# A change to a kernel

A Trainium2 kernel in raw Bass. Each change is traced through the code before it is run; then its result is given, and at the end why.

## The inputs

From the reference program:

~~~python
kernel_name = 'mk_adj_preln_d2_adj_r2_659172'
_drawn_inputs = setup_inputs
def setup_inputs(seed: int=0):
    np.random.seed(seed)
    _w = jnp.asarray
    def _rec_inputs():
        import jax
        import jax.numpy as jnp
        _gk = jax.random.key(seed)
        x = -0.0005207 + 1.001 * jax.random.normal(jax.random.fold_in(_gk, 1), (8192, 128), jnp.float32)
        _a = jax.random.bernoulli(jax.random.fold_in(_gk, 2), 0.00195312, (8192, 8192))
        _a = jnp.logical_or(_a, jnp.swapaxes(_a, -1, -2))
        _a = jnp.logical_or(_a, jnp.eye(8192, dtype=bool))
        _af = _a.astype(jnp.float32)
        adj = _af
        return (x, adj)
    x, adj = _rec_inputs()
    def _L0_gnn_setup():
        import jax, jax.numpy as jnp
        import numpy as np
        N = 4096
        D = 128
        ALPHA = 0.2
        NEG_INF = -9000000000000000.0
        key = jax.random.key(seed)
        k1, k2, k3, k4, k5, k6 = jax.random.split(key, 6)
        inputs = jax.random.normal(k1, (N, D), dtype=jnp.float32)
        adj = (jax.random.uniform(k2, (N, N)) < 32.0 / N).astype(jnp.float32)
        adj = jnp.maximum(adj, jnp.eye(N, dtype=jnp.float32))
        cmt_weight = jax.random.uniform(k3, (N, 1), dtype=jnp.float32)
        W = jax.random.normal(k4, (D, D), dtype=jnp.float32) * (1.0 / np.sqrt(D))
        a1 = jax.random.normal(k5, (D, 1), dtype=jnp.float32) * 0.1
        a2 = jax.random.normal(k6, (D, 1), dtype=jnp.float32) * 0.1
        return {'inputs': inputs, 'adj': adj, 'cmt_weight': cmt_weight, 'W': W, 'a1': a1, 'a2': a2}
    _L0_gnn_all = _L0_gnn_setup()
    _L0_gnn_in = {k: v for k, v in _L0_gnn_all.items() if k in ('cmt_weight', 'W', 'a1', 'a2')}
    del _L0_gnn_all
    def _L1_gnn_setup():
        import jax, jax.numpy as jnp
        import numpy as np
        N = 10000
        D = 128
        F = 128
        K = F // 8
        key = jax.random.key(seed)
        k1, k2, k3, k4, k5 = jax.random.split(key, 5)
        h = jax.random.normal(k1, (N, D), dtype=jnp.float32)
        adj = jax.random.uniform(k2, (N, N), dtype=jnp.float32)
        W1 = jax.random.normal(k3, (D, K), dtype=jnp.float32) * 0.05
        W2 = jax.random.normal(k4, (K, D, F), dtype=jnp.float32) * 0.05
        b = jax.random.normal(k5, (K, F), dtype=jnp.float32) * 0.05
        return {'h': h, 'adj': adj, 'W1': W1, 'W2': W2, 'b': b}
    _L1_gnn_all = _L1_gnn_setup()
    _L1_gnn_in = {k: v for k, v in _L1_gnn_all.items() if k in ('W1', 'W2', 'b')}
    del _L1_gnn_all
    return {'x': x, 'adj': adj, 'L0_gnn_cmt_weight': _L0_gnn_in['cmt_weight'], 'L0_gnn_W': _L0_gnn_in['W'], 'L0_gnn_a1': _L0_gnn_in['a1'], 'L0_gnn_a2': _L0_gnn_in['a2'], 'L1_gnn_W1': _L1_gnn_in['W1'], 'L1_gnn_W2': _L1_gnn_in['W2'], 'L1_gnn_b': _L1_gnn_in['b']}
def setup_inputs(seed=0):
    import zlib
    import numpy as np
    out = dict(_drawn_inputs(seed))
    spreads = {}
    factors = {'L0_gnn_a1': 6.427, 'L1_gnn_b': 6.357}
    for name, (base, spread) in spreads.items():
        noise = np.random.default_rng([zlib.crc32(name.encode()), seed]).standard_normal(out[name].shape)
        drawn = base * np.exp(spread * noise) if base else spread * noise
        out[name] = jnp.asarray(drawn.astype(out[name].dtype))
    for name, factor in factors.items():
        out[name] = (out[name] * factor).astype(out[name].dtype)
    return out
~~~

## The kernel

This version passes the check below. Parts that the changes do not touch are left out, as marked.

~~~python
from contextlib import ExitStack
import concourse.bass as bass
from concourse import mybir
FP32 = mybir.dt.float32
BF16 = mybir.dt.bfloat16
FP32R = mybir.dt.float32r
U8 = mybir.dt.uint8
U16 = mybir.dt.uint16
ALU = mybir.AluOpType
ACT = mybir.ActivationFunctionType
AX = mybir.AxisListType
EPS = 1e-5
SLOPE = 0.2
EDGE = 64.0
def build(nc, x, adj, W, a1, a2, W1, W2, b, out):
    N, D = x.shape
    K = W1.shape[1]
    P = 128
    T = 8
    BLK = P * T
    NB = N // BLK
    NT = NB * T
    C = T // 2
    HB = 512
    IT = NB // 2
    HT = T // 2
# ... lines 27 to 30 left out
    zrow_d = nc.dram_tensor("zrow_d", [NT, P], FP32).ap()
    maskT_d = nc.dram_tensor("maskT_d", [NB, NB, P, C * BLK], U16).ap()
    msg_d = nc.dram_tensor("msg_d", [P, NT, 2 * D], FP32R).ap()
    keep_d = nc.dram_tensor("keep_d", [P, NT, 2 * D], FP32).ap()
    credit_d = nc.dram_tensor("credit_d", [1, P], FP32).ap()
    ctx = ExitStack()
    with ctx:
        def sb(name, shape, dt=FP32):
            return ctx.enter_context(nc.sbuf_tensor(name, shape, dt))
        def bank(name):
            return ctx.enter_context(nc.psum_tensor(name, [P, HB], FP32))
        def sem(name):
            return ctx.enter_context(nc.semaphore(name))
        adj_sb = sb("adj_sb", [P, 4, HT * BLK])
# ... lines 45 to 47 left out
        msgs = nc.alloc_sbuf_tensor_at("msgs", [P, NT, 2, D], FP32R, offset=msgs_at)
        mask32 = sb("mask32", [P, 2, 2, BLK], FP32R)
# ... lines 50 to 52 left out
        ut = sb("ut", [P, T, D + 1])
# ... lines 54 to 64 left out
        keep = sb("keep", [P, 2, 2 * D])
        msg = sb("msg", [P, 2, 2 * D], FP32R)
        msg32 = sb("msg32", [P, D])
# ... lines 68 to 106 left out
        masks = adj_sb[:, :, :].rearrange("p s n -> p (s n)").bitcast(U8)\
# ... lines 108 to 114 left out
        ot_ps = [bank("ot_ps0"), bank("ot_ps1"), bank("ot_ps2")]
# ... lines 116 to 121 left out
        ROW = D + 1
        GROUPS = [(0, 3), (3, 6), (6, 8)]
        NODE = h_ps[:, D:D + K]
        BIAS = h_ps[:, D + K:D + K + D]
# ... lines 126 to 146 left out
        turned = sem("turned")
        evicted = sem("evicted")
        mt_stored = [sem("mt_stored0"), sem("mt_stored1")]
        p_ready = sem("p_ready")
        p_used = [sem(f"p_used{r}") for r in range(4)]
        ot_copied = sem("ot_copied")
        den_step = sem("den_step")
        den_read = sem("den_read")
        xt_in = sem("xt_in")
        u_read = sem("u_read")
        x1_step = sem("x1_step")
        mv_done = sem("mv_done")
        std_done = sem("std_done")
        rstd_done = sem("rstd_done")
        xn_done = sem("xn_done")
# ... lines 162 to 164 left out
        node_copied = sem("node_copied")
        hw_done = sem("hw_done")
        hw_scaled = [sem("hw_scaled0"), sem("hw_scaled1")]
        fold_step = sem("fold_step")
        prod_read = sem("prod_read")
        cut_step = sem("cut_step")
        kept = sem("kept")
        msg_out = [sem("msg_out0"), sem("msg_out1")]
        keep_out = [sem("keep_out0"), sem("keep_out1")]
        msgs_in = [sem(f"msgs_in{s}") for s in range(NB)]
        masks_in = [sem(f"masks_in{q}") for q in range(4)]
        keeps_in = sem("keeps_in")
        conv_dve = sem("conv_dve")
        conv_act = sem("conv_act")
        conv_used = [[sem(f"conv_used{r}{h}") for h in range(2)] for r in range(2)]
# ... lines 180 to 190 left out
        PERIOD = 7
        def on_dve(first, t, ib):
            return ib == 0 or (first and t < T * PERIOD and t % PERIOD in (1, 4))
        def dve_count(first, t, ib):
            return sum(on_dve(first, v, h) for v in range(NT) for h in range(2) if (v, h) <= (t, ib))
        def act_count(first, t, ib):
            return sum(not on_dve(first, v, h) for v in range(NT) for h in range(2) if (v, h) <= (t, ib))
        first_dve = dve_count(True, NT, 0)
        first_act = act_count(True, NT, 0)
        def ends_block(jg):
            return isinstance(jg, int) and jg == IT - 1
        def attention_loop(eng, turn, start_block=None, end_block=None, alone=False):
            def one_block(ib, finish, last):
                if start_block:
                    start_block(ib, last)
                if alone or not finish:
                    turn(ib * IT, ib, 0, finish, False)
                with eng.Fori(1 if alone or not finish else 0, IT - 1) as jg:
                    turn(ib * IT + jg, ib, jg, finish, False)
                turn(ib * IT + IT - 1, ib, IT - 1, finish, last)
                if end_block:
                    end_block(ib)
            one_block(0, False, False)
            with eng.Fori(0, NB - 2) as before:
                one_block(before + 1, True, False)
            one_block(NB - 1, True, True)
        @block.sync
        def _(sp):
            for i in range(NB):
                sp.dma_start(wh[:, i * T:(i + 1) * T, :], x_v[i]).then_inc(x_in, 16)
            sp.dma_start(w_sb[:, :], W).then_inc(par_in, 16)
            sp.dma_start(a12[:, 0:1], a1).then_inc(par_in, 16)
            sp.dma_start(a12[:, 1:2], a2).then_inc(par_in, 16)
            sp.dma_start(b_sb[:, :], b).then_inc(par_in, 16)
            sp.dma_start(wcat[:, K * D:K * D + K], W1).then_inc(par_in, 16)
            sp.dma_start(wcat[:, 0:K * D].rearrange("c (k f) -> c k f", f=D),
                         W2.rearrange("k c f -> c k f")).then_inc(w2_in, 16)
            def turn(i, ib, jg, finish, last):
                for p in range(2):
                    for h in range(2):
                        q = 2 * p + h
                        sp.wait_ge(adj_cast[q], i)
                        sp.dma_start(adj_sb[:, q, :].rearrange("p (t n) -> p t n", n=BLK),
                                     adj_v[bass.ds(ib, 1), :, h * HT:(h + 1) * HT,
                                           bass.ds((2 * jg + p) * BLK, BLK)].rearrange("i p t n -> (i p) t n"))\
                          .then_inc(adj_in[q], 16)
            attention_loop(sp, turn)
            for q in range(4):
                sp.wait_ge(adj_cast[q], NB * IT)
            for p in range(2):
                sp.wait_ge(mt_stored[p], 16 * 2 * IT)
            def load_messages(s):
                sp.dma_start(msgs[:, s * T:(s + 1) * T, :, :].rearrange("p n c f -> p (n c f)").bitcast(FP32),
                             msg_d[:, s * T:(s + 1) * T, :].rearrange("p n f -> p (n f)").bitcast(FP32))\
                  .then_inc(msgs_in[s], 16)
            def load_masks(ii, s):
                q = s % 4
                if isinstance(ii, int) and s >= 4:
                    sp.wait_ge(conv_dve, dve_count(True, (s - 3) * T - 1, 1))
                    sp.wait_ge(conv_act, act_count(True, (s - 3) * T - 1, 1))
                elif not isinstance(ii, int):
                    sp.wait_ge(conv_dve, first_dve + (ii - 1) * NT + (s - 3) * T)
                    sp.sem_inc(past_sp, 1)
                    sp.wait_ge(conv_act, first_act + (ii - 1) * NT + (s - 3) * T)
                    sp.sem_inc(past_sp, 1)
                sp.dma_start(masks_w[:, q, :, :],
                             maskT_d[s, bass.ds(2 * ii, 2), :, :].rearrange("i p w -> p i w"))\
                  .then_inc(masks_in[q], 16)
            def load_kept(ii):
                sp.wait_ge(out_ready, ii * 4 + 4)
                sp.dma_start(keeps[:, :, :], keep_d[:, bass.ds(2 * T * ii, 2 * T), :]).then_inc(keeps_in, 16)
            for s in range(4):
                load_masks(0, s)
            sp.wait_ge(turned, C * NB * NB)
            for p in range(2):
                sp.wait_ge(mt_stored[p], 16 * NB * IT)
            for r in range(4):
                sp.wait_ge(p_used[r], 4 * NB * IT)
            for s in range(NB):
                sp.wait_ge(kept, (s + 1) * T + 2)
                load_messages(s)
                if s >= 4:
                    load_masks(0, s)
            load_kept(0)
            with sp.Fori(0, NB // 2 - 1) as before:
                for s in range(NB):
                    load_masks(before + 1, s)
                load_kept(before + 1)
        @block.gpsimd
        def _(pool):
            pool.sem_inc(prod_read, 1)
            pool.sem_inc(kept, 1)
            pool.memset(ident[:, :], 0.0).then_inc(consts, 1)
            pool.memset(ident16[:, :], 0.0).then_inc(consts, 1)
# ... lines 285 to 292 left out
            for stored in (msg_out[1], keep_out[1]):
                pool.dma_start(credit_d, ones[0:1, :]).then_inc(stored, 16)
                pool.wait_ge(stored, 16)
            def confirm(p, count):
                pool.wait_ge(msg_out[p], 16 * count)
                pool.wait_ge(keep_out[p], 16 * count)
                pool.sem_inc(kept, 1)
            def finish_tile(p, u, m):
                confirm(1 - p, u + 1)
                for g in range(2):
                    pool.wait_ge(hw_scaled[g], 2 * m + 3)
                for r, n in enumerate((8, 4, 2)):
                    if r:
                        pool.wait_ge(fold_step, 3 * m + r)
                    pool.tensor_tensor(prod[:, 0:n, :], prod[:, 0:n, :], prod[:, n:2 * n, :], ALU.add)\
                        .then_inc(fold_step, 1)
                pool.wait_ge(fold_step, 3 * m + 3)
                pool.tensor_tensor(msg32[:, :], prod[:, 0, :], prod[:, 1, :], ALU.add).then_inc(prod_read, 1)
                high, low = msg[:, p, 0:D], msg[:, p, D:2 * D]
                pool.wait_ge(prod_read, m + 2)
                pool.sem_inc(past_pool, 1)
                pool.tensor_copy(high, msg32[:, :]).then_inc(cut_step, 1)
                pool.wait_ge(cut_step, 2 * m + 1)
                pool.tensor_tensor(low, msg32[:, :], high.bitcast(FP32), ALU.subtract).then_inc(cut_step, 1)
                pool.wait_ge(cut_step, 2 * m + 2)
                pool.sem_inc(past_pool, 1)
                pool.dma_start(msg_d[:, bass.ds(m, 1), :].bitcast(FP32), msg[:, p:p + 1, :].bitcast(FP32))\
                    .then_inc(msg_out[p], 16)
                pool.wait_ge(node_copied, 2 * m + 3)
                pool.wait_ge(xn_done, m + 1)
                pool.sem_inc(past_pool, 1)
                pool.dma_start(keep_d[:, bass.ds(m, 1), :], keep[:, p:p + 1, :]).then_inc(keep_out[p], 16)
            def load_z(ib):
                pool.dma_start(zbf[:, bass.ds((ib % 2) * BLK, BLK)],
                               zrow_d[bass.ds(ib * T, T), :].rearrange("t p -> (t p)").partition_broadcast(P))\
                    .then_inc(zb_in, 16)
            pool.wait_ge(z_stored, 16)
            load_z(0)
            def start_block(ib, last):
                if not last:
                    pool.wait_ge(zb_in, 16 * (ib + 1))
                    pool.wait_ge(p_ready, T * NB * ib)
                    load_z(ib + 1)
            def finish_block(ib):
                with pool.Fori(0, IT) as jg:
                    for p in range(2):
                        u = ib * IT + jg
                        finish_tile(p, u, 2 * u + p)
            start_block(0, False)
            with pool.Fori(0, NB - 2) as before:
                start_block(before + 1, False)
                finish_block(before)
            finish_block(NB - 2)
            finish_block(NB - 1)
            confirm(1, IT * NB + 1)
        @block.scalar
        def _(act):
            act.sem_inc(node_copied, 1)
            act.sem_inc(hw_scaled[0], 1)
            act.sem_inc(hw_scaled[1], 1)
            act.wait_ge(setup_pe, 2)
            act.activation(tr_sb[:, :], u_ps[:, 0:D], ACT.Copy).then_inc(setup_act, 1)
            act.activation(w1T, u_ps[0:K, D:2 * D], ACT.Copy).then_inc(setup_act, 1)
            act.wait_ge(setup_pe, 4)
            act.activation(wa[:, :], h_ps[:, 0:2], ACT.Copy).then_inc(setup_act, 1)
            act.activation(wcat[:, K * D + K:], h_ps[:, D:2 * D], ACT.Copy).then_inc(setup_act, 1)
            act.wait_ge(consts, 7)
            act.sem_inc(out_stored, 32)
            act.wait_ge(mv8_done, 1)
            act.activation(std8, mv8[:, :, 1], ACT.Sqrt, bias=eps[:, :]).then_inc(std8_done, 1)
            def project(i):
                for g in range(2):
                    act.wait_ge(xnT_done, 2 * i + g + 1)
                    act.wait_ge(wh_done, 2 * i)
                    act.activation(hT4[:, g, :], mt_ps[g][:, :], ACT.Relu,
                                   accum_out=hsum[:, bass.ds(2 * i + g, 1)]).then_inc(hT_done, 1)
                for g in range(2):
                    act.wait_ge(wh_done, 2 * i + g + 1)
                    act.activation(wh[:, bass.ds(T * i + 4 * g, 4), :],
                                   ot_ps[g][:, :].rearrange("p (t f) -> p t f", f=D), ACT.Copy).then_inc(wh_copied, 1)
            project(0)
            with act.Fori(1, NB) as i:
                project(i)
            def cast(q, part, count, turned_before):
                act.wait_ge(adj_in[q], 16 * count)
                act.wait_ge(turned, turned_before)
                t = q % 2 * HT + part * (HT // 2)
                ins = act.activation(m8[:, q // 2, t:t + HT // 2, :].rearrange("p t n -> p (t n)"),
                                     adj_sb[:, q, part * (HT // 2) * BLK:(part + 1) * (HT // 2) * BLK], ACT.Copy,
                                     scale=EDGE)
                if part == 1:
                    ins.then_inc(adj_cast[q], 1)
            def evict(chunk, k, p, use):
                act.wait_ge(turned, chunk + 1)
                if k == 0 and not (isinstance(use, int) and use == 0):
                    act.wait_ge(p_ready, T * (2 * use + p - 1))
                    act.wait_ge(mt_stored[p], 16 * use)
                act.activation(mt[:, p, k, :], mt_ps[k % 2][:, :].bitcast(U16), ACT.Copy).then_inc(evicted, 1)
            for q in range(4):
                for part in range(2 if q < 3 else 1):
# ... lines 393 to 399 left out
            act.wait_ge(setup_pe, 8)
            act.activation(whsum[:, :], u_ps[:, 0:D], ACT.Copy).then_inc(setup_act, 1)
            act.activation(zT[:, :], u_ps[0:NT, D:D + P], ACT.Copy).then_inc(setup_act, 1)
            act.wait_ge(setup_act, 9)
            act.dma_start(zrow_d, zT[:, :]).then_inc(z_stored, 16)
            evict(0, 0, 0, 0)
            evict(1, 1, 0, 0)
            def relu_h(m):
                act.wait_ge(hps_done, m + 2)
                act.activation(hT[:, :], h_ps[:, 0:D], ACT.Relu).then_inc(h_done, 1)
            def finish_tile(k, p, u, m, t, pb, cast_ahead=None, relu_done=False):
                if k == 1:
                    act.wait_ge(mv_done, m + 2)
                    act.activation(std[:, :], mv[:, 1:2], ACT.Sqrt, bias=eps[:, :]).then_inc(std_done, 1)
                if k == 2:
                    if cast_ahead:
                        cast_ahead()
                if k == 2:
                    if not relu_done:
                        relu_h(m)
                    act.wait_ge(node_done, m + 1)
                    act.activation(node[:, :], NODE, ACT.Copy).then_inc(node_copied, 1)
                    act.wait_ge(kept, m + 1)
                    act.activation(keep[:, p, D:2 * D], BIAS, ACT.Copy).then_inc(node_copied, 1)
                    act.wait_ge(node_copied, 2 * m + 3)
                    act.wait_ge(prod_read, m + 1)
                if k >= 2:
                    for g in ((0, 1) if k == 2 else (2, 3)):
                        act.wait_ge(hw_done, 4 * m + g + 1)
                        for j in range(4):
                            head = 4 * g + j
                            ins = act.activation(prod[:, head, :], hw_ps[g % 2][:, j * D:(j + 1) * D], ACT.Copy,
                                                 scale=node[:, head:head + 1])
                        ins.then_inc(hw_scaled[g % 2], 1)
            def load_xt(pb):
                act.wait_ge(mv_done, T * pb + 1)
                act.dma_start(xt[:, :, :], x_v[bass.ds(pb, 1)].rearrange("i p t f -> (i p) t f")).then_inc(xt_in, 16)
            def start_block(ib, last):
                if not (isinstance(ib, int) and ib == 0):
                    load_xt(ib - 1)
            def turn(i, ib, jg, finish, last):
                for p in range(2):
                    n = 2 * i + p
                    for k in range(C):
                        if k < 2:
                            evict(C * n + k + 2, k + 2, p, 0)
                        elif not (last and p == 1):
                            evict(C * n + k + 2, k - 2, 1 - p, i + p)
                        if k == 2:
                            act.wait_ge(evicted, C * n + C)
                            act.dma_start(maskT_d[bass.ds(2 * jg + p, 1), bass.ds(ib, 1), :, :]
                                          .rearrange("s i p w -> (s i p) w"),
                                          mt[:, p, :, :].rearrange("p c n -> p (c n)")).then_inc(mt_stored[p], 16)
                        ahead = None if last else lambda: cast(2 * p, 1, i + 2, C * n + C)
                        if finish:
                            u = i - IT
                            finish_tile(k, p, u, 2 * u + p, 2 * jg + p, ib - 1, ahead)
                        elif k == 2 and ahead:
                            ahead()
                        if k == 0:
                            if not (last and p == 1):
                                cast(3 if p == 0 else 1, 1, i + 1 + p, C * n)
                        if k == 1 and not last:
                            cast(2 * p, 0, i + 2, C * n + C)
                        if k == 2 and not last:
                            cast(2 * p + 1, 0, i + 2, C * n + C)
            def end_block(ib):
                act.wait_ge(p_used[3], 4 * IT * (ib + 1))
                if not (isinstance(ib, int) and ib == 0):
                    act.wait_ge(u_read, T * ib)
                    act.wait_ge(den_read, ib)
                for h, (t0, t1) in enumerate(GROUPS):
                    act.activation(ut[:, t0:t1, :].rearrange("p t f -> p (t f)"),
                                   ot_ps[h][:, 0:(t1 - t0) * ROW], ACT.Copy).then_inc(ot_copied, 1)
            attention_loop(act, turn, start_block, end_block)
            load_xt(NB - 1)
            def convert(ii, first, t):
                s, r = t // T, t % 2
                for ib in range(2):
                    if not on_dve(first, t, ib):
                        act.wait_ge(masks_in[s % 4], 16 * (ii * (NB // 4) + s // 4 + 1))
                        if not (first and t < 2):
                            act.wait_ge(conv_used[r][ib], ii * (NT // 2) + t // 2)
                        act.activation(mask32[:, r, ib, :], masks[:, s % 4, ib, t % T // 2, :, t % 2], ACT.Copy)\
                           .then_inc(conv_act, 1)
            def take_bank(ii, ib):
                act.wait_ge(conv_used[1][ib], (ii + 1) * (NT // 2))
                act.wait_ge(y_turned, 4 * ii + 4)
                act.activation(yT[:, 2 * ib * HB:(2 * ib + 1) * HB], acc_ps[2 * ib][:, :], ACT.Copy, scale=1.0 / EDGE)\
                   .then_inc(y_act, 1)
            def store_out(ii, h):
                act.wait_ge(out_ready, 4 * ii + 2 * h + 6)
                act.dma_start(out_v[bass.ds(2 * ii + h, 1)].rearrange("i p t f -> (i p) t f"),
                              outs[:, h * T:(h + 1) * T, :]).then_inc(out_stored, 16)
            for t in range(NT):
                mi, at = t // PERIOD, t % PERIOD
                if mi < T:
                    m = (NB - 1) * T + mi
                    u, p = (NB - 1) * IT + mi // 2, mi % 2
                    if at == 0:
                        finish_tile(1, p, u, m, mi, NB - 1)
                    elif at == 3:
                        relu_h(m)
                    elif at == 4:
                        finish_tile(2, p, u, m, mi, NB - 1, None, True)
                    elif at == 6:
                        finish_tile(3, p, u, m, mi, NB - 1)
                convert(0, True, t)
            act.wait_ge(prod_read, NT + 1)
            with act.Fori(1, NB // 2) as ii:
                for t in range(NT):
                    convert(ii, False, t)
                    if t == 0:
                        take_bank(ii - 1, 0)
# ... lines 514 to 522 left out
        def _(pe):
# ... lines 524 to 529 left out
            pe.wait_ge(setup_act, 2)
            pe.matmul(h_ps[:, 0:2], tr_sb[:, :], a12[:, :], start=True, stop=True).then_inc(setup_pe, 1)
            pe.matmul(h_ps[:, D:2 * D], w1T, b_sb[:, :], start=True, stop=True).then_inc(setup_pe, 1)
            pe.wait_ge(setup_act, 4)
            def project(i):
                pe.wait_ge(xn8_done, i + 1)
                pe.wait_ge(hT_done, 2 * i)
                for g in range(2):
                    for j in range(4):
                        ins = pe.transpose(mt_ps[g][:, j * D:(j + 1) * D], xn8[:, 4 * g + j, :], ident[:, :])
                    ins.then_inc(xnT_done, 1)
                for g in range(2):
                    pe.wait_ge(hT_done, 2 * i + g + 1)
                    pe.wait_ge(wh_copied, 2 * i)
                    for j in range(4):
                        rows = hT4[:, g, j * P:(j + 1) * P]
                        pe.matmul(ot_ps[g][:, j * D:(j + 1) * D], rows, w_sb[:, :], start=True, stop=True)
                        ins = pe.matmul(hw_ps[0][:, bass.ds(2 * T * i + 8 * g + 2 * j, 2)], rows, wa[:, :],
                                        start=True, stop=True)
                    ins.then_inc(wh_done, 1)
            project(0)
            with pe.Fori(1, NB) as i:
# ... lines 552 to 557 left out
            pe.wait_ge(setup_dve, 13)
            pe.matmul(u_ps[:, 0:D], hrep[:, :], w_sb[:, :], start=True, stop=True).then_inc(setup_pe, 1)
            pe.wait_ge(setup_act, 7)
            pe.transpose(u_ps[0:NT, D:D + P], zcol[:, :], ident[:, :]).then_inc(setup_pe, 1)
            def turn_mask(chunk, k, p, casts):
                if k == 0:
                    for h in range(2):
                        pe.wait_ge(adj_cast[2 * p + h], casts)
                if not (isinstance(chunk, int) and chunk < 2):
                    pe.wait_ge(evicted, chunk - 1)
                words = mt_ps[k % 2][:, :].bitcast(BF16)
                for t in range(T):
                    ins = pe.transpose(words[:, t * P:(t + 1) * P],
                                       m8[:, p, t, :].bitcast(BF16)[:, k:BLK // 2:C], ident16[:, :])
                ins.then_inc(turned, 1)
            turn_mask(0, 0, 0, 1)
            turn_mask(1, 1, 0, 1)
            def finish_tile(k, m, pb):
                if k == 2:
                    pe.wait_ge(h_done, m + 1)
                    pe.matmul(h_ps[:, D:D + K + D], hT[:, :], wcat[:, K * D:], start=True, stop=True)\
                      .then_inc(node_done, 1)
                if k >= 2:
                    for g in ((0, 1) if k == 2 else (2, 3)):
                        pe.wait_ge(hw_scaled[g % 2], 2 * m + g // 2 + 1)
                        pe.matmul(hw_ps[g % 2][:, :], hT[:, :], wcat[:, g * HB:(g + 1) * HB], start=True, stop=True)\
                          .then_inc(hw_done, 1)
            def finish_turn_h(m):
                pe.wait_ge(xn_done, m + 1)
                pe.wait_ge(node_copied, 2 * m + 1)
                pe.transpose(h_ps[:, 0:D], xn[:, :], ident[:, :]).then_inc(hps_done, 1)
            pe.wait_ge(w2_in, 16)
            pe.wait_ge(setup_act, 9)
            pe.wait_ge(wh_scaled, NB + 1)
            def start_block(ib, last):
                if not (isinstance(ib, int) and ib == 0):
                    pe.wait_ge(ot_copied, 3 * ib)
                for h in range(3):
                    pe.matmul(ot_ps[h][:, :], zeros16[:, :], zeros16[:, :].unsqueeze(1).to_broadcast([P, 4, P]), start=True, stop=False)
            def turn(i, ib, jg, finish, last):
                for p in range(2):
                    n = 2 * i + p
                    m = 2 * (i - IT) + p
                    for k in range(C):
                        if k < 2:
                            turn_mask(C * n + k + 2, k + 2, p, 0)
                        elif not (last and p == 1):
                            turn_mask(C * n + k + 2, k - 2, 1 - p, i + 1 + p)
                        for b_ in range(2):
                            r = 2 * (k % 2) + b_
                            pe.wait_ge(p_ready, 2 * (C * n + k) + b_ + 1)
                            end = ends_block(jg) and p == 1 and k == C - 1 and b_ == 1
                            rows = whx[:, bass.ds((2 * jg + p) * T + 2 * k + b_, 1), :].rearrange("p t f -> p (t f)")
                            for h, (t0, t1) in enumerate(GROUPS):
                                for t in range(t0, t1):
                                    ins = pe.matmul(ot_ps[h][:, (t - t0) * ROW:(t - t0 + 1) * ROW],
                                                    p_sb[:, r, t * P:(t + 1) * P], rows, start=False, stop=end and t == t1 - 1)
                            ins.then_inc(p_used[r], 1)
                            if finish and k == 2 and b_ == 0:
                                finish_turn_h(m)
                        if finish:
                            finish_tile(k, m, ib - 1)
            attention_loop(pe, turn, start_block)
            def turn_result(ii):
                pe.wait_ge(y_act, 2 * ii + 2)
                pe.wait_ge(y_dve, 2 * ii + 2)
                pe.wait_ge(out_ready, 4 * ii + 4)
                for g in range(4):
                    for j in range(4):
                        ins = pe.transpose(y_ps[g][:, j * P:(j + 1) * P],
                                           yT[:, (4 * g + j) * P:(4 * g + j + 1) * P], ident[:, :])
                    ins.then_inc(y_turned, 1)
            def gather(ii, first):
                for t in range(NT):
                    s, r = t // T, t % 2
                    if t % T == 0:
                        pe.wait_ge(msgs_in[s], 16)
                    for ib in range(2):
                        if t == 0 and not first:
                            pe.wait_ge(y_act, 2 * (ii - 1) + ib + 1)
                            pe.wait_ge(y_dve, 2 * (ii - 1) + ib + 1)
                        if first and on_dve(first, t, ib):
                            pe.wait_ge(conv_dve, dve_count(True, t, ib))
                        elif first:
                            pe.wait_ge(conv_act, act_count(True, t, ib))
                        elif on_dve(first, t, ib):
                            pe.wait_ge(conv_dve, first_dve + (ii - 1) * NT + t + 1)
                        else:
                            pe.wait_ge(conv_act, first_act + (ii - 1) * NT + t + 1)
                        pe.sem_inc(past_pe, 1)
                        for c in range(2):
                            for h in range(2):
                                ins = pe.matmul(acc_ps[2 * ib + h][:, :], msgs[:, t, c, :],
                                                mask32[:, r, ib, h * HB:(h + 1) * HB],
                                                start=t == 0 and c == 0, stop=t == NT - 1 and c == 1)
                        ins.then_inc(conv_used[r][ib], 1)
                    mi, at = t // PERIOD, t % PERIOD
                    if first and mi < T:
                        m = (NB - 1) * T + mi
                        if at == 1:
                            finish_turn_h(m)
                        elif at == 2:
                            finish_tile(2, m, NB - 1)
                        elif at == 4:
                            finish_tile(3, m, NB - 1)
                    if t == 1 and not first:
                        turn_result(ii - 1)
            pe.wait_ge(ot_copied, 3 * NB)
            pe.wait_ge(evicted, C * NB * NB)
            gather(0, True)
# ... lines 668 to 671 left out
        def _(dve):
# ... lines 673 to 675 left out
            with dve.Fori(0, NB) as i:
                for t in range(T):
                    ins = dve.bn_stats(stat8[:, bass.ds(T * i + t, 1), :].rearrange("p t s -> p (t s)"),
                                       wh[:, bass.ds(T * i + t, 1), :].rearrange("p t f -> p (t f)"))
                ins.then_inc(stats8, 1)
            dve.wait_ge(stats8, NB)
            for n in range(NT):
# ... lines 683 to 687 left out
            def norm(i):
                dve.wait_ge(xnT_done, 2 * i)
                for t in range(T):
                    ins = dve.tensor_scalar(xn8[:, t, :], wh[:, bass.ds(T * i + t, 1), :]
                                            .rearrange("p t f -> p (t f)"),
                                            mv8[:, bass.ds(T * i + t, 1), 0:1].rearrange("p t s -> p (t s)"),
                                            rstd8[:, bass.ds(T * i + t, 1)], ALU.subtract, ALU.mult)
                ins.then_inc(xn8_done, 1)
# ... lines 696 to 728 left out
            def finish_tile(k, p, u, m, t, pb):
                x1 = keep[:, p, 0:D]
                if k == 0:
                    dve.wait_ge(den_read, pb + 1)
                    dve.scalar_tensor_tensor(att[:, :], whsum[:, :], empty[:, bass.ds(t, 1)],
                                             ut[:, bass.ds(t, 1), 0:D].rearrange("p t f -> p (t f)"),
                                             ALU.mult, ALU.add).then_inc(u_read, 1)
                elif k == 1:
                    dve.wait_ge(u_read, m + 1)
                    dve.tensor_scalar(att[:, :], att[:, :], rden[:, bass.ds(t, 1)], 0.0, ALU.mult, ALU.max)\
                       .then_inc(x1_step, 1)
                    dve.wait_ge(x1_step, 3 * m + 1)
                    dve.wait_ge(xt_in, 16 * (pb + 1))
                    dve.wait_ge(kept, m + 1)
                    dve.tensor_tensor(x1, att[:, :], xt[:, bass.ds(t, 1), :].rearrange("p t f -> p (t f)"), ALU.add)\
                       .then_inc(x1_step, 1)
                    dve.wait_ge(x1_step, 3 * m + 2)
                    dve.bn_stats(stat[:, :], x1).then_inc(x1_step, 1)
                    dve.wait_ge(x1_step, 3 * m + 3)
                    dve.sem_inc(past_dve, 1)
                    dve.bn_aggr(mv[:, :], stat[:, :]).then_inc(mv_done, 1)
                elif k == 2:
                    dve.wait_ge(std_done, m + 1)
                    dve.reciprocal(rstd[:, :], std[:, :]).then_inc(rstd_done, 1)
                    dve.wait_ge(rstd_done, m + 1)
                    dve.wait_ge(hps_done, m + 1)
                    dve.tensor_scalar(xn[:, :], x1, mv[:, 0:1], rstd[:, :], ALU.subtract, ALU.mult)\
                       .then_inc(xn_done, 1)
            def weigh(n, i, ib, p, k, b_, tile):
                r = 2 * (k % 2) + b_
                dve.wait_ge(p_used[r], 4 * i + 2 * p + k // 2)
                dve.scalar_tensor_tensor(p_sb[:, r, :], zbf[:, bass.ds((ib % 2) * BLK, BLK)],
                                         qcol[:, bass.ds(tile + b_, 1)], mtb[:, p, k, :, b_],
                                         ALU.max, ALU.mult).then_inc(p_ready, 1)
            def turn(i, ib, jg, finish, last):
                for p in range(2):
                    n = 2 * i + p
                    u = i - IT
                    for k in range(C):
                        c = C * n + k
                        tile = (2 * jg + p) * T + 2 * k
                        dve.wait_ge(evicted, c + 1)
                        weighed = p == 0 and k == 0 and isinstance(jg, int) and jg == 0
                        if not weighed:
                            weigh(n, i, ib, p, k, 0, tile)
                        if finish and k < 3:
                            finish_tile(k, p, u, 2 * u + p, 2 * jg + p, ib - 1)
                        if not weighed:
                            weigh(n, i, ib, p, k, 1, tile)
            def start_weights(ib):
                dve.wait_ge(zb_in, 16 * (ib + 1))
                dve.wait_ge(evicted, C * NB * ib + 1)
                for b_ in range(2):
                    weigh(NB * ib, IT * ib, ib, 0, 0, b_, 0)
            def end_block(ib):
                if not (isinstance(ib, int) and ib == NB - 1):
                    start_weights(ib + 1)
                dve.wait_ge(ot_copied, 3 * ib + 3)
                dve.tensor_scalar(empty[:, :], ut[:, :, D], 0.0, None, ALU.is_equal).then_inc(den_step, 1)
                dve.wait_ge(den_step, 2 * ib + 1)
                dve.scalar_tensor_tensor(den[:, :], empty[:, :], float(N), ut[:, :, D], ALU.mult, ALU.add)\
                   .then_inc(den_step, 1)
                dve.wait_ge(den_step, 2 * ib + 2)
                dve.reciprocal(rden[:, :], den[:, :]).then_inc(den_read, 1)
            start_weights(0)
            attention_loop(dve, turn, None, end_block, alone=True)
            def convert(ii, first, t):
                s, r = t // T, t % 2
                for ib in range(2):
                    if on_dve(first, t, ib):
                        dve.wait_ge(masks_in[s % 4], 16 * (ii * (NB // 4) + s // 4 + 1))
                        if not (first and t < 2):
                            dve.wait_ge(conv_used[r][ib], ii * (NT // 2) + t // 2)
                        dve.tensor_copy(mask32[:, r, ib, :], masks[:, s % 4, ib, t % T // 2, :, t % 2])\
                           .then_inc(conv_dve, 1)
            def take_bank(ii, ib):
                h = 2 * ib + 1
                dve.wait_ge(conv_used[1][ib], (ii + 1) * (NT // 2))
                dve.wait_ge(y_turned, 4 * ii + 4)
                dve.tensor_scalar(yT[:, h * HB:(h + 1) * HB], acc_ps[h][:, :], 1.0 / EDGE, None, ALU.mult)\
                   .then_inc(y_dve, 1)
            def add_rows(ii, g):
                rows = outs[:, 4 * g:4 * g + 4, :]
                if g == 0:
                    dve.wait_ge(keeps_in, 16 * (ii + 1))
                    dve.wait_ge(out_stored, 32 * ii + 32)
                dve.wait_ge(y_turned, 4 * ii + g + 5)
                dve.tensor_tensor(rows, y_ps[g][:, :].rearrange("p (n f) -> p n f", f=D),
                                  keeps[:, 4 * g:4 * g + 4, D:2 * D], ALU.add).then_inc(y_step, 1)
                dve.wait_ge(y_step, 4 * ii + g + 1)
                dve.scalar_tensor_tensor(rows, rows, 0.0, keeps[:, 4 * g:4 * g + 4, 0:D], ALU.max, ALU.add)\
                   .then_inc(out_ready, 1)
            def finish_last(mi, steps):
                for k in steps:
                    finish_tile(k, mi % 2, (NB - 1) * IT + mi // 2, (NB - 1) * T + mi, mi, NB - 1)
            finish_last(0, (0, 1))
            for t in range(NT):
                mi, at = t // PERIOD, t % PERIOD
                if at == 1 and mi < T:
                    finish_last(mi, (2,))
                elif at == PERIOD - 1 and mi + 1 < T:
                    finish_last(mi + 1, (0, 1))
                convert(0, True, t)
            dve.wait_ge(prod_read, NT + 1)
            with dve.Fori(1, NB // 2) as ii:
                for t in range(NT):
                    convert(ii, False, t)
                    if t == 0:
                        take_bank(ii - 1, 0)
# ... lines 838 to 844 left out
_INS = ["x", "adj", "L0_gnn_W", "L0_gnn_a1", "L0_gnn_a2", "L1_gnn_W1", "L1_gnn_W2", "L1_gnn_b"]
def kernel(**inputs):
# ... lines 847 to 851 left out
    for name in _INS:
        a = _np.ascontiguousarray(inputs[name])
        arrays[f"in_{name}_dram"] = a
        args.append(nc.dram_tensor(f"in_{name}_dram", a.shape, mybir.dt.from_np(a.dtype), kind="ExternalInput").ap())
    shape = inputs["x"].shape
    args.append(nc.dram_tensor("out_0_dram", shape, FP32, kind="ExternalOutput").ap())
# ... lines 858 to 861 left out
~~~

## The check

Each version is built for the chip and then run in the instruction-level simulator with its race detector on. The run must end, and the outputs must be finite and agree with the reference within bounds. A version can fail by a data race, a semaphore race, a deadlock, NaN or inf, wrong values, a read of memory that it has not written, or a refusal by the build. The simulator fills memory that was never written with NaN and refuses most reads of bytes that still belong to an earlier tile. The race detector takes semaphore waits and drains, with what follows from them, as order. Queue order serves between TensorE's matmuls and transposes, except in the row-tile case below; on another engine it does not order a compute instruction's write after an earlier compute instruction's read, whatever the distance. It also counts as data races, when nothing orders them, two engines on one PSUM bank and 32-partition quadrant, reads included; two matmuls from different row tiles of one tiling mode into one bank and quadrant; and two Pool instructions in which different Q7 cores both read or both write the same 16 partitions, the cores being counted from each operand's start partition. A wait on an engine's compute instruction covers its earlier compute instructions. Most reads of SBUF or PSUM bytes last written under another tensor's name are refused, padding included.

## Change 1, to the kernel above

~~~diff
--- before.py
+++ after.py
@@ -150,6 +150,7 @@
         p_ready = sem("p_ready")
         p_used = [sem(f"p_used{r}") for r in range(4)]
         ot_copied = sem("ot_copied")
+        ot_done = sem("ot_done")
         den_step = sem("den_step")
         den_read = sem("den_read")
         xt_in = sem("xt_in")
@@ -266,15 +267,16 @@
                 sp.wait_ge(mt_stored[p], 16 * NB * IT)
             for r in range(4):
                 sp.wait_ge(p_used[r], 4 * NB * IT)
-            for s in range(NB):
+            for s in range(NB - 1):
                 sp.wait_ge(kept, (s + 1) * T + 2)
                 load_messages(s)
-                if s >= 4:
-                    load_masks(0, s)
+            for s in range(4, NB):
+                load_masks(0, s)
             load_kept(0)
             with sp.Fori(0, NB // 2 - 1) as before:
                 for s in range(NB):
                     load_masks(before + 1, s)
+                sp.wait_ge(kept, NT + 2)
                 load_kept(before + 1)
         @block.gpsimd
         def _(pool):
@@ -297,10 +299,7 @@
                 pool.wait_ge(msg_out[p], 16 * count)
                 pool.wait_ge(keep_out[p], 16 * count)
                 pool.sem_inc(kept, 1)
-            def finish_tile(p, u, m):
-                confirm(1 - p, u + 1)
-                for g in range(2):
-                    pool.wait_ge(hw_scaled[g], 2 * m + 3)
+            def fold(m):
                 for r, n in enumerate((8, 4, 2)):
                     if r:
                         pool.wait_ge(fold_step, 3 * m + r)
@@ -308,6 +307,11 @@
                         .then_inc(fold_step, 1)
                 pool.wait_ge(fold_step, 3 * m + 3)
                 pool.tensor_tensor(msg32[:, :], prod[:, 0, :], prod[:, 1, :], ALU.add).then_inc(prod_read, 1)
+            def finish_tile(p, u, m):
+                confirm(1 - p, u + 1)
+                for g in range(2):
+                    pool.wait_ge(hw_scaled[g], 2 * m + 3)
+                fold(m)
                 high, low = msg[:, p, 0:D], msg[:, p, D:2 * D]
                 pool.wait_ge(prod_read, m + 2)
                 pool.sem_inc(past_pool, 1)
@@ -343,8 +347,31 @@
                 start_block(before + 1, False)
                 finish_block(before)
             finish_block(NB - 2)
-            finish_block(NB - 1)
-            confirm(1, IT * NB + 1)
+            for r in range(4):
+                pool.wait_ge(p_used[r], 4 * NB * IT)
+            for p in range(2):
+                pool.wait_ge(mt_stored[p], 16 * NB * IT)
+            pool.wait_ge(turned, C * NB * NB)
+            for mi in range(T):
+                u, p, m = (NB - 1) * IT + mi // 2, mi % 2, (NB - 1) * T + mi
+                if mi == 0:
+                    confirm(1 - p, u + 1)
+                else:
+                    pool.wait_ge(keep_out[1 - p], 16 * (u + 1))
+                    pool.sem_inc(kept, 1)
+                for g in range(2):
+                    pool.wait_ge(hw_scaled[g], 2 * m + 3)
+                fold(m)
+                pool.wait_ge(prod_read, m + 2)
+                pool.tensor_copy(msgs[:, m, 0, :], msg32[:, :]).then_inc(cut_step, 1)
+                pool.wait_ge(cut_step, 2 * m + 1)
+                pool.tensor_tensor(msgs[:, m, 1, :], msg32[:, :], msgs[:, m, 0, :].bitcast(FP32), ALU.subtract)\
+                    .then_inc(cut_step, 1)
+                pool.wait_ge(node_copied, 2 * m + 3)
+                pool.wait_ge(xn_done, m + 1)
+                pool.dma_start(keep_d[:, m:m + 1, :], keep[:, p:p + 1, :]).then_inc(keep_out[p], 16)
+            pool.wait_ge(keep_out[1], 16 * (IT * NB + 1))
+            pool.sem_inc(kept, 1)
         @block.scalar
         def _(act):
             act.sem_inc(node_copied, 1)
@@ -434,9 +461,17 @@
             def load_xt(pb):
                 act.wait_ge(mv_done, T * pb + 1)
                 act.dma_start(xt[:, :, :], x_v[bass.ds(pb, 1)].rearrange("i p t f -> (i p) t f")).then_inc(xt_in, 16)
-            def start_block(ib, last):
+            def copy_sums(ib):
                 if not (isinstance(ib, int) and ib == 0):
-                    load_xt(ib - 1)
+                    act.wait_ge(u_read, T * ib)
+                    act.wait_ge(den_read, ib)
+                for h, (t0, t1) in enumerate(GROUPS):
+                    if h < 2:
+                        act.wait_ge(ot_done, 2 * ib + h + 1)
+                    else:
+                        act.wait_ge(p_used[3], 4 * IT * (ib + 1))
+                    act.activation(ut[:, t0:t1, :].rearrange("p t f -> p (t f)"),
+                                   ot_ps[h][:, 0:(t1 - t0) * ROW], ACT.Copy).then_inc(ot_copied, 1)
             def turn(i, ib, jg, finish, last):
                 for p in range(2):
                     n = 2 * i + p
@@ -450,6 +485,10 @@
                             act.dma_start(maskT_d[bass.ds(2 * jg + p, 1), bass.ds(ib, 1), :, :]
                                           .rearrange("s i p w -> (s i p) w"),
                                           mt[:, p, :, :].rearrange("p c n -> p (c n)")).then_inc(mt_stored[p], 16)
+                        if ends_block(jg) and p == 1 and k == 2:
+                            load_xt(ib)
+                        if ends_block(jg) and p == 1 and k == 3:
+                            copy_sums(ib)
                         ahead = None if last else lambda: cast(2 * p, 1, i + 2, C * n + C)
                         if finish:
                             u = i - IT
@@ -463,16 +502,7 @@
                             cast(2 * p, 0, i + 2, C * n + C)
                         if k == 2 and not last:
                             cast(2 * p + 1, 0, i + 2, C * n + C)
-            def end_block(ib):
-                act.wait_ge(p_used[3], 4 * IT * (ib + 1))
-                if not (isinstance(ib, int) and ib == 0):
-                    act.wait_ge(u_read, T * ib)
-                    act.wait_ge(den_read, ib)
-                for h, (t0, t1) in enumerate(GROUPS):
-                    act.activation(ut[:, t0:t1, :].rearrange("p t f -> p (t f)"),
-                                   ot_ps[h][:, 0:(t1 - t0) * ROW], ACT.Copy).then_inc(ot_copied, 1)
-            attention_loop(act, turn, start_block, end_block)
-            load_xt(NB - 1)
+            attention_loop(act, turn)
             def convert(ii, first, t):
                 s, r = t // T, t % 2
                 for ib in range(2):
@@ -491,6 +521,8 @@
                 act.wait_ge(out_ready, 4 * ii + 2 * h + 6)
                 act.dma_start(out_v[bass.ds(2 * ii + h, 1)].rearrange("i p t f -> (i p) t f"),
                               outs[:, h * T:(h + 1) * T, :]).then_inc(out_stored, 16)
+            for t in range(2):
+                convert(0, True, t)
             for t in range(NT):
                 mi, at = t // PERIOD, t % PERIOD
                 if mi < T:
@@ -504,7 +536,8 @@
                         finish_tile(2, p, u, m, mi, NB - 1, None, True)
                     elif at == 6:
                         finish_tile(3, p, u, m, mi, NB - 1)
-                convert(0, True, t)
+                if t >= 2:
+                    convert(0, True, t)
             act.wait_ge(prod_read, NT + 1)
             with act.Fori(1, NB // 2) as ii:
                 for t in range(NT):
@@ -590,9 +623,9 @@
             pe.wait_ge(setup_act, 9)
             pe.wait_ge(wh_scaled, NB + 1)
             def start_block(ib, last):
-                if not (isinstance(ib, int) and ib == 0):
-                    pe.wait_ge(ot_copied, 3 * ib)
                 for h in range(3):
+                    if not (isinstance(ib, int) and ib == 0):
+                        pe.wait_ge(ot_copied, 3 * ib - 2 + h)
                     pe.matmul(ot_ps[h][:, :], zeros16[:, :], zeros16[:, :].unsqueeze(1).to_broadcast([P, 4, P]), start=True, stop=False)
             def turn(i, ib, jg, finish, last):
                 for p in range(2):
@@ -612,6 +645,8 @@
                                 for t in range(t0, t1):
                                     ins = pe.matmul(ot_ps[h][:, (t - t0) * ROW:(t - t0 + 1) * ROW],
                                                     p_sb[:, r, t * P:(t + 1) * P], rows, start=False, stop=end and t == t1 - 1)
+                                if end and h < 2:
+                                    ins.then_inc(ot_done, 1)
                             ins.then_inc(p_used[r], 1)
                             if finish and k == 2 and b_ == 0:
                                 finish_turn_h(m)
@@ -630,7 +665,9 @@
             def gather(ii, first):
                 for t in range(NT):
                     s, r = t // T, t % 2
-                    if t % T == 0:
+                    if s == NB - 1:
+                        pe.wait_ge(cut_step, 2 * t + 2)
+                    elif t % T == 0:
                         pe.wait_ge(msgs_in[s], 16)
                     for ib in range(2):
                         if t == 0 and not first:
@@ -780,9 +817,21 @@
                 dve.wait_ge(evicted, C * NB * ib + 1)
                 for b_ in range(2):
                     weigh(NB * ib, IT * ib, ib, 0, 0, b_, 0)
+            def convert(ii, first, t):
+                s, r = t // T, t % 2
+                for ib in range(2):
+                    if on_dve(first, t, ib):
+                        dve.wait_ge(masks_in[s % 4], 16 * (ii * (NB // 4) + s // 4 + 1))
+                        if not (first and t < 2):
+                            dve.wait_ge(conv_used[r][ib], ii * (NT // 2) + t // 2)
+                        dve.tensor_copy(mask32[:, r, ib, :], masks[:, s % 4, ib, t % T // 2, :, t % 2])\
+                           .then_inc(conv_dve, 1)
             def end_block(ib):
                 if not (isinstance(ib, int) and ib == NB - 1):
                     start_weights(ib + 1)
+                else:
+                    for t in range(2):
+                        convert(0, True, t)
                 dve.wait_ge(ot_copied, 3 * ib + 3)
                 dve.tensor_scalar(empty[:, :], ut[:, :, D], 0.0, None, ALU.is_equal).then_inc(den_step, 1)
                 dve.wait_ge(den_step, 2 * ib + 1)
@@ -792,15 +841,6 @@
                 dve.reciprocal(rden[:, :], den[:, :]).then_inc(den_read, 1)
             start_weights(0)
             attention_loop(dve, turn, None, end_block, alone=True)
-            def convert(ii, first, t):
-                s, r = t // T, t % 2
-                for ib in range(2):
-                    if on_dve(first, t, ib):
-                        dve.wait_ge(masks_in[s % 4], 16 * (ii * (NB // 4) + s // 4 + 1))
-                        if not (first and t < 2):
-                            dve.wait_ge(conv_used[r][ib], ii * (NT // 2) + t // 2)
-                        dve.tensor_copy(mask32[:, r, ib, :], masks[:, s % 4, ib, t % T // 2, :, t % 2])\
-                           .then_inc(conv_dve, 1)
             def take_bank(ii, ib):
                 h = 2 * ib + 1
                 dve.wait_ge(conv_used[1][ib], (ii + 1) * (NT // 2))
@@ -828,7 +868,8 @@
                     finish_last(mi, (2,))
                 elif at == PERIOD - 1 and mi + 1 < T:
                     finish_last(mi + 1, (0, 1))
-                convert(0, True, t)
+                if t >= 2:
+                    convert(0, True, t)
             dve.wait_ge(prod_read, NT + 1)
             with dve.Fori(1, NB // 2) as ii:
                 for t in range(NT):
~~~

### Trace

1. The hunks in order.
 - New semaphore `ot_done`.
 - SP: `load_messages` runs for s = 0..6 only; `load_masks(0, 4..7)` follow as a group; `kept >= NT + 2` moves into the last loop, before `load_kept(before + 1)`.
 - Pool: `fold(m)` is split out; the last block is unrolled, writes `msgs[:, m, 0/1, :]` directly, and no longer stores to `msg_d`.
 - ACT: `copy_sums` and `load_xt` move from block ends and starts into the last `turn` (p = 1, k = 3 and k = 2); `convert(0, True, 0..1)` moves before the last tiles.
 - PE: the `ot_copied` wait is per bank; `ot_done` is raised for banks 0 and 1; gather waits on `cut_step` for s = 7.
 - DVE: `convert` is defined earlier; t = 0, 1 run in the last `end_block`.

2. Sizes: NB = 8, T = 8, NT = 64, C = 4, IT = 4.
 `ot_done` rises twice per block, on the last matmul of h = 0 and of h = 1, only when `end` is true (jg the Python int 3, p = 1, k = 3, b_ = 1). ACT waits `2 * ib + h + 1`: 1, 2 in block 0, 7, 8 in block 3, 15, 16 in block 7. Bank 2 keeps `p_used[3] >= 16 * (ib + 1)`. All increments come from PE in order.
 While ACT reads `ot_ps[0]`, PE may write `ot_ps[1]`, a different bank. Does the next block's zero matmul hit a bank still being copied? `ot_copied >= 3 * ib - 2 + h` gives 1, 2, 3 for ib = 1 and 19, 20, 21 for ib = 7, exactly the copy of bank h. Closed.

3. Can ACT hang at k = 3 in `copy_sums`? It waits for PE's k = 3, b_ = 1 matmuls. PE first needs `turn_mask(C * n + 5)`, hence `evicted >= C * n + 4 `, reached by ACT earlier; ACT's own evict of C*n+5 precedes the copy. PE's k = 2 tile work needs `h_done` and `hw_scaled`, from ACT's k = 2. PE's `finish_tile(3)` comes after the matmuls awaited.
 DVE needs `evicted >= C * n + 4` (ACT's k = 1), `std_done` (ACT's k = 1) and `hps_done` (PE's k = 2 of the previous tile). Nothing depends on later ACT work. `u_read >= 8 * ib` is reached at DVE's k = 0 of this same p = 1 tile, and `den_read >= ib` in the previous `end_block`. No cycle.

4. `ut`, `empty` and `rden` reuse. ACT overwrites `ut` after `u_read` and `den_read`. DVE's `end_block` rewrites `empty` after `ot_copied >= 3 * ib + 3`, which ACT raises only after waiting for `u_read`. The last read of `rden` is covered by `x1_step` waits. The order survives the move.

5. `load_xt(ib)` at the end of block ib waits `mv_done >= 8 * ib + 1`. ACT's tile at p = 1, k = 1 already waited for m + 2 with m = 8*ib - 1, the same number. The last `xt` read precedes that `bn_aggr`. Loads run for pb = 0..7 once each, so `xt_in >= 16 * (pb + 1)` still fits. Block 0 waits for 1, as the old call `load_xt(0)` did.

6. Pool counts in the last block. `kept` is 1 at the start and m + 2 after tile m's confirmation. Tile 56: `confirm(1, 29)` needs 29 stores on slot 1, the credit plus tiles 1..55: exact. It raises `kept` to 58, SP's need for s = 6, and all messages of tiles up to 55 are then stored. Later tiles skip `msg_out`, rightly, since none is issued; `keep_out` alone releases `keep`. Tile 63 gives 65 and the final increment 66 = NT + 2. `keep_d` tiles 0..15 are covered by 58 for `load_kept(0)`; the others by 66.

7. Does the next tile overwrite `msg32` under the subtraction? After the subtraction no `cut_step >= 2 * m + 2` wait stands on Pool, a suspicious omission, since queue order does not serve there. The next `fold` waits `fold_step >= 3 * m + 3` (new m) before it writes `msg32`; that count comes from Pool compute instructions issued after the subtraction, and a wait on an engine's compute instruction covers its earlier compute instructions. The copy reads `msg32` after `prod_read >= m + 2`, and the subtraction reads the high half after `cut_step >= 2 * m + 1`. Closed by the fold waits.

8. PE reads `msgs[:, t, c, :]` for t = 56..63 after `cut_step >= 2 * t + 2`: 114 for tile 56, 128 for tile 63, the subtraction's increment. Tile m equals t. The bytes are written under the name `msgs`, in FP32R, as `msg` was. GpSimd stays in SBUF. Later rounds only read.

9. Does Pool write `msgs` over buffers still in use? The placement of `msgs_at` is left out. Slot 7 formerly waited for `kept` 66. Pool repeats SP's `p_used`, `mt_stored` and `turned` waits: PE's reads of p, DVE's reads of zbf, mt and the transposes of m8 are all behind them. An overlap of slot 7 alone with tile buffers cannot be read from the printed lines.

10. Similarly `load_kept(0)` formerly came after `kept` 66 and now may run while tiles 56..63 finish. The allocation of `keeps` is left out; its printed source, `keep_d` rows 0..15, is ready. This remains a residual unknown, not a demonstrated fault.

11. Gather progress. PE finishes tile 63 at t = 53, ACT at t = 55, DVE at t = 50; PE first needs `cut_step` at t = 56. ACT's converts before t = 55 need gathers only through t = 52. Pool needs no gather later than t = 53. SP's s = 4 mask waits for conversions through t = 7, which need `msgs_in[0]`, already issued. For s = 7, conversions through t = 31 need `msgs_in` up to 3. No cycle.

12. Early `convert` for t = 0, 1: `masks_in[0] >= 16` comes from SP after every `adj_cast` reaches 32, all in the attention loop. `mask32` slots r = 0, 1 are fresh. DVE's order of counts is t = 0 ib 0, then t = 1 ib 0 and 1; ACT's is t = 0 ib 1: `dve_count` and `act_count` agree. The remaining loops skip t < 2, so nothing is doubled. PE still waits for `ot_copied` 24 before using its accumulators.

13. `keep` reuse: tile 58 waits `kept >= 59`, raised at tile 57 after `keep_out[0] >= 464`, tile 56's store. The DMA itself waits `node_copied` and `xn_done`. Closed.

14. No printed line yields a fault. The riskiest new access is Pool's direct write of `msgs` slot 7, closed by its repeated `p_used`, `mt_stored` and `turned` waits towards old users and by `cut_step >= 2 * t + 2` towards PE. The unseen placement of `msgs` and `keeps` is the remaining risk, which would show as a data race. The forecast is a pass.

Verdict before the run: it passes the check (chance of passing: 77 in 100).

### Result

The version failed with a data race.

~~~text
RaceCondition: Single-core race (core 0)
WRITE(adj_sb) without proper synchronization with prior op READ(adj_sb) which is Activation instruction #1938, but this WRITE is only synchronized with Activation instructions through #1937. The current op is SDMA packets on HWDGE queue of SP (qSPDynamicHW) engines 0,1,2,3,4,5,6,7,8,9,10,11,12,13,14,15 (#159 on engine 0).
Prior Instruction I-2228 : ACT Activation wait:S[conv_used11]>=23 out=[dt.float32r@mask32_set+3072:[[4096, 128], [1, 1024]]] in=[dt.uint8@adj_sb_set+30721:[[65536, 128], [2, 1024]], 0, 1, 0] func=ActivationFunctionType.Copy  update:S[conv_act]++1
Current Instruction I-334 :  SP DMACopy out=[dt.uint16@adj_sb_set+8192:[[32768, 128], [4096, 2], [1, 4096]], R64[SP_bcreg0_lo:SP_bcreg0_hi]] in=[dt.uint16@maskT_d_set:R[SP_tmp_332][[4096, 128], [524288, 2], [1, 4096]], R64[SP_bcreg0_lo:SP_bcreg0_hi]] queue=qSPDynamicHW mode=Copy oob_is_err=True cce_op=AluOpType.bypass single_packet=False ant_dge_precooked=True  update:S[masks_in1]+=16
~~~

## Trying a fix

The unsynchronized write is SP's `load_masks(before + 1, 1)` into mask slot 1. The prior read is ACT #1938, `convert(0, True, 47)` for ib = 1: `conv_used11` >= 23, byte 30721. SP waits for `conv_act` >= `first_act` - 16 = 48 - 16 = 32, counting one ACT conversion per t. In the first round DVE takes ib = 1 at t = 50 and 53, so only 14 ACT conversions follow t = 47. Count 34 is needed; 32 ends at t = 44. Other waits reach only #1937. Formerly `kept` >= 66, before the loop, covered ACT's t = 47; the change moved it behind these loads. SP needs the first round's true count. Correcting it keeps the loads early; slot 0 has the same slip (24 for 28). The `conv_dve` counts suffice.

~~~diff
--- before.py
+++ after.py
@@ -253,5 +253,6 @@
                     sp.wait_ge(conv_dve, first_dve + (ii - 1) * NT + (s - 3) * T)
                     sp.sem_inc(past_sp, 1)
-                    sp.wait_ge(conv_act, first_act + (ii - 1) * NT + (s - 3) * T)
+                    act_done = max((s - 3) * T, act_count(True, (s + 5) * T - 1, 1) - first_act)
+                    sp.wait_ge(conv_act, first_act + (ii - 1) * NT + act_done)
                     sp.sem_inc(past_sp, 1)
                 sp.dma_start(masks_w[:, q, :, :],
~~~

The offsets become -20, -14 and -8 for s = 0, 1, 2 and stay unchanged from s = 3. At ii = 1 they end exactly at t = 39, 47 and 55, the slots' last readers. Later rounds wait for conversions through t = 43 and 49, whose masks were issued earlier, so no deadlock follows. The remaining risk is another order formerly supplied by `kept` 66, chiefly the unseen placement of `keeps` and the output buffers. A pass is likely. Chance of passing: 83 in 100.

The patched version passed the check.

The pass confirms the cure: the second round's first mask loads now wait for the first round's true ACT counts, though the patched version was not run on a chip. In later rounds the same line waits for four conversions more than needed at s = 0 and two at s = 1. That is a little extra order; nothing the change set out to do is given up. Two details of the try need correction. The offset at s = 2 was already -8, so only s = 0 and s = 1 change. At s = 0 the count of 28 ends at ACT's t = 38, its last read of that slot, because DVE makes both conversions at t = 39. The forecast's worry over left-out placements was a guess, and the run raised no fault there.

## Why change 1 failed

The deciding rule: a count on `conv_act` by itself orders a DMA after an ACT read only if it reaches at least that read's own place in ACT's sequence; otherwise another wait must supply the order. The constant `(s - 3) * T` in `load_masks` fits a round with one ACT conversion per t, which the first round is not. Before the change, `kept` = 66 ahead of `load_messages(7)` hid this, since it follows ACT's tile 63 scaling at t = 55.

Results on a chip could be harmed: the Trainium skill's architecture overview calls unsynchronised access to the same memory by parallel engines a real hazard. The damage depends on timing and was not run.

The trace in hindsight. No step visited `load_masks(before + 1, s)` in the second round. Step 1 noted that `kept >= NT + 2` had moved, and step 6 checked the count only for `load_kept`. Steps 9 and 10 considered the old wait for message slot 7 and for `keeps`, but not for the mask slots. Step 11 traced masks only within round 0.

Evaluating the `conv_act` wait at ii = 1 for each s would have shown the shortfalls at s = 0 and s = 1; for s = 2 and 3 the counts agree, at 40 and 48. At s = 0 the `conv_dve` wait of 56 covers the gap: DVE's t = 43 follows PE's use of t = 41. At s = 1 it stops one ACT conversion short.

Step 14 named a data race as the remaining risk, but placed it in the placement of `msgs` and `keeps`. Its opening claim, that no printed line yields a fault, is false, since this wait is printed. Step 3 has a harmless slip: the `hw_scaled >= 2 * m + 1` that PE needs at k = 2 comes from ACT's k = 3 of the previous tile, not from ACT's k = 2. The patched version leaves the moved `kept` wait where the change put it.

To carry over. When a change moves or removes a semaphore wait, list every later instruction that it also ordered, on that queue or through it on others, and recompute whether the waits that remain suffice. Check especially a count formula that assumes a uniform rate across a first round where work is split differently.
